# A change to a kernel

A Trainium2 kernel in raw Bass for eight cores. Each change is traced through the code before it is run; then its result is given, and at the end why.

## The inputs

From the reference program:

~~~python
kernel_name = 'mk_seq_preln_d1_jaxref_2048_7141a3'
~~~

The reference program's inputs, by name, type and shape, before any split over the cores:

~~~text
L0_attn_x: float32 [1, 16384, 2048]
L0_attn_W: float32 [2048, 2048]
L0_attn_lam_logit: float32 [4]
L0_attn_eta: float32 [4]
L0_attn_gamma: float32 [2048]
L0_attn_beta: float32 [2048]
L0_ffn_SU_ug: float32 [2048]
L0_ffn_SU_dp: float32 [8192]
L0_ffn_Wscale_ug: float32 [16384]
L0_ffn_Wscale_dp: float32 [2048]
L0_ffn_W_up: float32 [8192, 2048]
L0_ffn_W_gate: float32 [8192, 2048]
L0_ffn_W_down: float32 [2048, 8192]
~~~

## The kernel

This version passes the check below. Parts that the changes do not touch are left out, as marked.

~~~python
import numpy as np
import contextlib
import concourse.bass as bass
import concourse.mybir as mybir
from concourse.bass_utils import run_bass_kernel_spmd
F32 = mybir.dt.float32
BF16 = mybir.dt.bfloat16
AF = mybir.ActivationFunctionType
ALU = mybir.AluOpType
NCORE = 8
T = 2048
D = 2048
J = 8192
TC = T // 128
DC = D // 128
JC = J // 128
PREV = (NCORE - 1) * TC
NX = PREV + TC
NB = D // 64
NS = 4 * JC
EPS = 1e-5
# ... lines 22 to 28 stand in the diff
        tiles.append(("O", j))
# ... lines 30 to 32 left out
OWN_AT = [n for n, (kind, _) in enumerate(XTILES) if kind == "O"]
# ... lines 34 to 42 stand in the diff
    xown = nc.dram_tensor("xown", [T, D], F32, kind="ExternalInput")
    wzT = nc.dram_tensor("wzT", [D, D], F32, kind="ExternalInput")
    wug = nc.dram_tensor("wug", [2 * JC, 128, DC * 128], F32, kind="ExternalInput")
    wdn = nc.dram_tensor("wdn", [NB, 128, JC * 64], F32, kind="ExternalInput")
# ... lines 47 to 50 left out
    gammain = nc.dram_tensor("gammain", [1, D], F32, kind="ExternalInput")
    betain = nc.dram_tensor("betain", [1, D], F32, kind="ExternalInput")
# ... lines 53 to 55 left out
    v_dram = nc.dram_tensor("v_dram", [4, 128, JC, 512], BF16, kind="Internal")
    wdh_dram = nc.dram_tensor("wdh_dram", [NB, 128, JC, 64], BF16, kind="Internal")
    top = contextlib.ExitStack()
    def sem(name):
        return top.enter_context(nc.semaphore(name))
    def sb(name, shape, dt=F32):
        return top.enter_context(nc.sbuf_tensor(name, shape, dt))
    def ps(stack, name, shape, dt=F32):
        return stack.enter_context(nc.psum_tensor(name, shape, dt))
# ... lines 65 to 67 left out
    s_p = [sem(f"s_p{i}") for i in range(RING)]
    s_o = [sem("s_o0"), sem("s_o1")]
# ... lines 70 to 79 stand in the diff
    s_x2 = [sem(f"s_x2{i}") for i in range(8)]
    s_y = [sem(f"s_y{i}") for i in range(8)]
    pe_x = sem("pe_x")
    pe_xt = sem("pe_xt")
    pe_z = sem("pe_z")
    pe_cl = sem("pe_cl")
    pe_h = sem("pe_h")
    pe_ut = sem("pe_ut")
    pe_uh = sem("pe_uh")
    pe_gate = sem("pe_gate")
    pe_up = sem("pe_up")
# ... lines 91 to 99 left out
    dv_clm = sem("dv_clm")
    dv_hbn = sem("dv_hbn")
    dv_hmv = sem("dv_hmv")
    dv_hg = sem("dv_hg")
    dv_x2 = sem("dv_x2")
    dv_ut = sem("dv_ut")
    dv_uh = sem("dv_uh")
    dv_bu = sem("dv_bu")
    dv_v = sem("dv_v")
# ... lines 109 to 115 left out
    ac_ex = sem("ac_ex")
# ... lines 117 to 128 stand in the diff
    gp_rs = sem("gp_rs")
    gp_w4 = sem("gp_w4")
    gp_xb = sem("gp_xb")
# ... lines 132 to 134 left out
    h128_s = cpc_s[:, 0:128]
    i128b_s = cpc_s[:, 128:256]
    lnl = sb("lnl", [128, 5])
    nhalf = sb("nhalf", [128, 2])
# ... lines 139 to 146 stand in the diff
    mv = sb("mv", [128, 2 * NX])
    rs = sb("rs", [128, 4])
    rso = sb("rso", [128, TC])
    veps = sb("veps", [128, 2])
    bst = [sb(f"bst{i}", [128, 24]) for i in range(3)]
    vscT = sb("vscT", [128, JC])
# ... lines 153 to 161 stand in the diff
    xb = at("xb", [128, D], BF16, 124 * K)
    z = [at(f"z{j}", [128, D], BF16, (128 + 4 * j) * K) for j in range(TC)]
# ... lines 164 to 174 left out
    dec = [at(f"dec{k}", [128, 128], F32, (148 + k) * K) for k in range(4)]
    cpa_s = at("cpa_s", [128, 10 + PREV], F32, 152 * K)
# ... lines 177 to 218 stand in the diff
        col = 64 + 16 * ("sum", "ssq", "m2", "sqm", "var", "veps", "hrs", "xrs", "nb").index(name) + j
        return mv[:, col:col + 1]
    def wr_mov(i, k):
        return wr[i][:, :].rearrange("p (b c d) -> p b c d", b=8, c=4)[:, :, k, :]
    def wh_product(n, part):
# ... lines 224 to 232 stand in the diff
            pe.wait_ge(s_p[i % RING], 16 * (i // RING + 1))
# ... lines 234 to 237 left out
            pe.matmul(pp[:, 64:68], ones[:, :], w8b[i % 8][:, 4:8],
                      start=False, stop=(i == PREV - 1)).then_inc(pe_x, 1)
        def own_transposes(j, half):
            pe.wait_ge(ac_xb, j + 1)
            if 2 * j + half:
                pe.wait_ge(ac_xt, 2 * j + half)
            for c in range(8 * half, 8 * half + 8):
                ins = pe.transpose(pt[:, (c % 8) * 128:(c % 8 + 1) * 128],
                                   xb[:, c * 128:(c + 1) * 128], i128b_s)
            ins.then_inc(pe_xt, 1)
# ... lines 248 to 290 left out
        for s in range(4):
            for c in range(DC):
                ins = pe.matmul(pcl[s][0:68, :], pppad[:, c * 68:(c + 1) * 68],
# ... lines 294 to 346 stand in the diff
                return
# ... lines 348 to 350 left out
                pe.wait_ge(ac_wh, m - 1)
# ... lines 352 to 393 stand in the diff
                if dq == 0 and quad % 2 == 0:
                    pe.wait_ge(s_vp[quad // 2], 16 * (tb + 1))
                pe.wait_ge(s_wr[n % 8], 16 * (n // 8 + 1))
                for k in range(4):
                    c = quad * 4 + k
                    for t in range(4):
                        ins = pe.matmul(pd[grp % 2][t][:, :],
                                        vb[tb % 2][:, c * 512 + t * 128:c * 512 + (t + 1) * 128],
                                        wr_mov(n % 8, k), start=(c == 0), stop=(c == JC - 1))
                ins.then_inc(pe_q, 1)
    def dve_program(dv):
        steps = [0]
        def step(ins):
            steps[0] += 1
            ins.then_inc(dv_step, 1)
# ... lines 409 to 449 left out
        for n, (kind, i) in enumerate(XTILES):
# ... lines 451 to 460 left out
            ins.then_inc(dv_bn, 1)
# ... lines 462 to 466 left out
        dv.wait_ge(pe_x, PREV)
        dv.tensor_copy(csum[:, :], pp[:, 64:68]).then_inc(dv_cs, 1)
        dv.wait_ge(dv_cs, 1)
        dv.tensor_sub(pppad[:, :].rearrange("p (c m) -> p c m", m=68)[:, :, 64:68],
                      pp[:, 0:64].rearrange("p (c k) -> p c k", k=4),
                      csum[:, :].rearrange("p (o k) -> p o k", o=1).broadcast_to([128, DC, 4])
                      ).then_inc(dv_pp, 1)
# ... lines 474 to 521 stand in the diff
        def wh_op(b, k):
            lvl, sub = k // 2, k % 2
            src = (win, wbp, wbq, wbp, wbq, wbp)[lvl]
            dst = (wbp, wbq, wbp, wbq, wbp, wbf[b % 2])[lvl]
            lo, hi = halves(src, 1 << lvl)
            out = halves(dst, 1 << lvl)[sub]
            if sub == 0:
                if lvl == 0:
                    dv.wait_ge(s_wdn, 16 * (b + 1))
                if lvl == 5 and b >= 2:
                    dv.wait_ge(pe_wh, 8 * (b - 1))
                if b or lvl:
                    dv.wait_ge(dv_bf, 12 * b + 2 * lvl)
                dv.tensor_add(out, lo, hi).then_inc(dv_bf, 1)
            elif lvl == 0:
                dv.tensor_sub(out, lo, hi).then_inc(dv_raw, 1)
                dv.wait_ge(dv_raw, b + 1)
                dv.sem_inc(dv_bf, 1)
            elif lvl == 5:
                dv.tensor_sub(out, lo, hi).then_inc(dv_wh, 1)
                dv.wait_ge(dv_wh, b + 1)
                dv.sem_inc(dv_bf, 1)
# ... lines 544 to 577 stand in the diff
                for k in ((0,), (1,), (2, 3, 4), (5, 6, 7), (8, 9, 10, 11))[m % 5]:
                    wh_op(m // 5, k)
        dv.wait_ge(s_wsd, 16)
        for grp in range(16):
            dq = grp % 4
            dv.wait_ge(pe_q, 16 * (grp + 1))
            for t in range(4):
# ... lines 585 to 587 left out
                dv.tensor_mul(ye[t][:, :], pd[grp % 2][t][:, :],
                              wsd_b[:, dq * 512:(dq + 1) * 512]).then_inc(dv_t, 1)
# ... lines 590 to 594 left out
    def act_program(ac):
        ac.dma_start(out=cpa_s[:, :], in_=cpain[:, :]).then_inc(s_lam, 16)
        ac.dma_start(out=cpc_s[:, :], in_=cpcin[:, :]).then_inc(s_const, 16)
        ac.dma_start(out=cpb_s[:, :], in_=cpbin[:, :]).then_inc(s_const, 16)
        ac.dma_start(out=ex_s[:, :], in_=exin[:, :]).then_inc(s_const, 16)
# ... lines 600 to 629 left out
        def own_z(j, q):
# ... lines 631 to 635 left out
            ac.activation(z[j][:, q * 512:(q + 1) * 512], pz[m % 2][:, :], AF.Identity,
                          scale=rso[:, j:j + 1]).then_inc(ac_z, 1)
        for j in range(TC):
# ... lines 639 to 644 left out
                own_z(j - 1, 3)
# ... lines 646 to 686 stand in the diff
            if m is None:
                return
            b, i = m // 8, m % 8
            ac.wait_ge(pe_wh, m + 1)
            if b >= 2 and i == 0:
# ... lines 692 to 729 stand in the diff
            if n >= 8:
                ac.wait_ge(s_y[n % 8], 16 * (n // 8))
# ... lines 732 to 738 stand in the diff
            tb, dq, t = n // 16, n // 4 % 4, n % 4
            r = (tb * 4 + t) * 128
            ac.wait_ge(dv_y, n + 1)
            ac.dma_start(out=yout[r:r + 128, dq * 512:(dq + 1) * 512],
                         in_=xe[n % 8][:, :]).then_inc(s_y[n % 8], 16)
# ... lines 744 to 747 left out
        for i in range(8):
# ... lines 749 to 786 stand in the diff
                         ).then_inc(s_vp[p], 16)
        def load_wr(n):
            dq, quad = n // 16 % 4, n % 16
# ... lines 790 to 830 stand in the diff
            tb, q = n // 64, n % 64
            sy.wait_ge(pe_q, n - 7)
            load_wr(n)
            if tb < 3 and q >= 16 and q % 4 == 0 and q < 48:
                if tb and q == 16:
                    sy.wait_ge(pe_q, 64 * tb)
                load_v(tb + 1, (q - 16) // 4)
    def pool_program(gp):
        steps = [0]
        def step(ins):
            steps[0] += 1
            ins.then_inc(gp_step, 1)
# ... lines 843 to 863 left out
        for p in range(NX // 2):
# ... lines 865 to 871 left out
            for n in (2 * p, 2 * p + 1):
                if XTILES[n][0] == "O":
                    j = XTILES[n][1]
                    gp.tensor_scalar(rso[:, j:j + 1], r[:, n % 2:n % 2 + 1], -1.0, 1.0, ALU.mult,
                                     ALU.mult).then_inc(gp_rs, 1)
# ... lines 877 to 880 left out
                if i >= 8:
                    gp.wait_ge(pe_x, i - 7)
# ... lines 883 to 885 left out
                gp.tensor_scalar(w8b[i % 8][:, 4:8], w8b[i % 8][:, 0:4], mv[:, 2 * n:2 * n + 1],
                                 1.0, ALU.mult, ALU.mult).then_inc(gp_w4, 1)
                if i >= 3 and i + RING - 3 < PREV:
# ... lines 889 to 907 stand in the diff
            wait_step()
            step(gp.tensor_tensor(stat("sqm", j), stat("m2", j), stat("m2", j), ALU.mult))
# ... lines 910 to 912 left out
            step(gp.tensor_tensor(stat("xrs", j), stat("var", j), nhalf[:, 0:1], ALU.pow))
# ... lines 914 to 926 stand in the diff
                gp.wait_ge(ac_wh, 8 * (b + 1))
                gp.dma_start(out=wdh_dram[b, :, :, :].rearrange("q c d -> q (c d)"),
# ... lines 929 to 936 stand in the diff
# ... lines 937 to 969 left out
    wug = np.ascontiguousarray(np.stack([by_j(W_up), by_j(W_gate)], axis=1)
                               ).reshape(2 * JC, 128, DC * 128)
    wdn = np.ascontiguousarray(W_down.reshape(NB, 64, JC, 128).transpose(0, 3, 2, 1)
                               ).reshape(NB, 128, JC * 64)
# ... lines 974 to 1013 left out
~~~

## The check

Each version is built for the chip and then run in the instruction-level simulator with its race detector on. The run must end, and the outputs must be finite and agree with the reference within bounds. A version can fail by a data race, a semaphore race, a deadlock, NaN or inf, wrong values, a read of memory that it has not written, or a refusal by the build. The simulator fills memory that was never written with NaN and refuses most reads of bytes that still belong to an earlier tile. The race detector takes semaphore waits and drains, with what follows from them, as order. Queue order serves between TensorE's matmuls and transposes, except in the row-tile case below; on another engine it does not order a compute instruction's write after an earlier compute instruction's read, whatever the distance. It also counts as data races, when nothing orders them, two engines on one PSUM bank and 32-partition quadrant, reads included; two matmuls from different row tiles of one tiling mode into one bank and quadrant; and two Pool instructions in which different Q7 cores both read or both write the same 16 partitions, the cores being counted from each operand's start partition. A wait on an engine's compute instruction covers its earlier compute instructions. Most reads of SBUF or PSUM bytes last written under another tensor's name are refused, padding included.

## Change 1, to the kernel above

~~~diff
--- before.py
+++ after.py
@@ -22,7 +22,7 @@
 SCALE = 64.0
 RING = 11
 FAR = 5.0e5
-WH0 = 8
+WH0 = 32
 def tile_order():
     tiles = []
     for j in range(TC):
@@ -34,9 +34,37 @@
 PREV_AT = [n for n, (kind, _) in enumerate(XTILES) if kind == "P"]
 PERIOD = 7
 Z_BY = [0, 0, 10, 20, 30, 40, 50, 58]
-SLOTS = [(0, 0), (0, 1), (1, 0), (1, 1), (0, 2), (1, 2), (0, 3), (1, 3)]
-SLOTS += [(jc, g) for jc in range(2, JC) for g in range(4)]
-LAST_SLOT = [max(n for n, s in enumerate(SLOTS) if s[0] == jc) for jc in range(JC)]
+def slot_order():
+    slots, visit_of = [], []
+    visits = []
+    def block(jcs, groups):
+        first = len(visits)
+        visits.extend(jcs)
+        for g in groups:
+            for i, jc in enumerate(jcs):
+                slots.append((jc, g))
+                visit_of.append(first + i)
+    for jc in range(8):
+        block([jc], [0])
+    block([8, 9, 10, 11], [0, 1])
+    block([12, 13, 14, 15], [0, 1, 2])
+    block([0, 1], [1, 2, 3])
+    for jc in range(2, 8):
+        block([jc], [1, 2, 3])
+    for jc in range(8, 12):
+        block([jc], [2, 3])
+        block([jc + 4], [3])
+    for jc in range(16, JC):
+        block([jc], [0, 1, 2, 3])
+    return slots, visit_of, visits
+SLOTS, VISIT_OF, VISITS = slot_order()
+LAST_SLOT = [max(n for n, v in enumerate(VISIT_OF) if v == w) for w in range(len(VISITS))]
+SLOT_OF = {s: n for n, s in enumerate(SLOTS)}
+H_AT = {7: 7, 8: 13, 9: 19, 10: 26, 11: 40, 12: 44, 13: 57, 14: 63, 15: 70}
+T_AT = {1: 23, 2: 61, 3: 99}
+U_AT = {1: 31, 2: 69, 3: 107}
+SQ_AT = {5: 6, 6: 12, 7: 19, 8: 25, 9: 30, 10: 37, 11: 56, 12: 70, 13: 73, 14: 77, 15: 94}
+XH_AT = {5: 9, 6: 15, 7: 21, 8: 28, 9: 33, 10: 40, 11: 59, 12: 72, 13: 75, 14: 79, 15: 97}
 def build_nc():
     nc = bass.Bass("TRN2", target_bir_lowering=False)
     xfull = nc.dram_tensor("xfull", [PREV * 128, D], F32, kind="ExternalInput")
@@ -70,10 +98,10 @@
     s_gb = sem("s_gb")
     s_x = [sem(f"s_x{i}") for i in range(3)]
     s_x2st = [sem(f"s_x2st{i}") for i in range(3)]
-    s_wst = [sem(f"s_wst{i}") for i in range(3)]
+    s_wc = [sem(f"s_wc{i}") for i in range(4)]
     s_wdn = sem("s_wdn")
     s_wdh = [sem("s_wdh0"), sem("s_wdh1")]
-    s_vst = [sem("s_vst0"), sem("s_vst1")]
+    s_vst = [sem(f"s_vst{i}") for i in range(4)]
     s_vp = [sem(f"s_vp{i}") for i in range(8)]
     s_wr = [sem(f"s_wr{i}") for i in range(8)]
     s_wsd = sem("s_wsd")
@@ -117,12 +145,12 @@
     ac_xb = sem("ac_xb")
     ac_xt = sem("ac_xt")
     ac_z = sem("ac_z")
+    ac_h = sem("ac_h")
     ac_sq = sem("ac_sq")
     ac_xh = sem("ac_xh")
     ac_ut = sem("ac_ut")
     ac_uh = sem("ac_uh")
     ac_sil = sem("ac_sil")
-    ac_wc = sem("ac_wc")
     ac_wh = sem("ac_wh")
     gp_lam = sem("gp_lam")
     gp_step = sem("gp_step")
@@ -139,8 +167,6 @@
     bmat = sb("bmat", [128, 128], BF16)
     amat = sb("amat", [68, T], BF16)
     clpad = sb("clpad", [128, 132], BF16)
-    pppad = sb("pppad", [128, DC * 68], BF16)
-    ew = sb("ew", [128, 4 * PREV])
     ones = sb("ones", [128, 128], BF16)
     csum = sb("csum", [128, 4])
     w8b = [sb(f"w8b{i}", [128, 8], BF16) for i in range(8)]
@@ -153,9 +179,12 @@
     wsgT = sb("wsgT", [128, JC])
     suT = sb("suT", [128, DC])
     K = 1024
-    arena = nc.sbuf_base
+    arena = nc.sbuf_base + 4096
     def at(name, shape, dt, off):
         return nc.alloc_sbuf_tensor_at(name, shape, dt, offset=arena + off)
+    ew = at("ew", [128, 4 * PREV], F32, -4096)
+    pppad = at("pppad", [128, DC * 68], BF16, -4096 + 16 * PREV)
+    silb = [at(f"silb{i}", [128, 512], F32, -4096 + 2048 * i) for i in range(2)]
     wz = at("wz", [128, DC * D], BF16, 0)
     ring = [at(f"ring{i}", [128, D], BF16, (64 + 4 * i) * K) for i in range(RING)]
     xo = [at(f"xo{i}", [128, D], F32, (108 + 8 * i) * K) for i in range(2)]
@@ -177,42 +206,54 @@
     lam_s = cpa_s[:, 0:10]
     expo_s = cpa_s[:, 10:10 + PREV]
     uT_s = at("uT_s", [128, DC * T], BF16, 0)
-    hg = at("hg", [128, D], F32, 64 * K)
-    xt = [at(f"xt{i}", [128, D], F32, (72 + 8 * i) * K) for i in range(3)]
+    xt3 = [at("xt0", [128, D], F32, 72 * K), at("xt1", [128, D], F32, 64 * K),
+           at("xt2", [128, D], F32, 48 * K)]
+    xt14 = at("xt14", [128, D], F32, 168 * K)
+    hs = [at(f"hs{i}", [128, D], F32, (80 + 8 * i) * K) for i in range(2)]
     xh = [at(f"xh{i}", [128, D], BF16, (96 + 4 * i) * K) for i in range(4)]
     gam_b = at("gam_b", [128, D], F32, 112 * K)
     bet_b = at("bet_b", [128, D], F32, 120 * K)
-    ubf = at("ubf", [128, DC * 512], BF16, 128 * K)
     clm = at("clm", [68, D], BF16, 192 * K)
+    ubf3 = at("ubf3", [128, DC * 512], BF16, 176 * K)
     win = at("win", [128, JC * 64], F32, 64 * K)
     wbp = at("wbp", [128, JC * 64], BF16, 80 * K)
     wbq = at("wbq", [128, JC * 64], BF16, 88 * K)
     wbf = [at(f"wbf{i}", [128, JC * 64], BF16, (96 + 8 * i) * K) for i in range(2)]
     who = [at(f"who{i}", [128, JC * 64], BF16, (112 + 8 * i) * K) for i in range(2)]
-    wst = [at(f"wst{i}", [128, DC * 128], F32, (144 + 8 * i) * K) for i in range(3)]
-    wcb = [at(f"wcb{i}", [128, DC * 128], BF16, (168 + 4 * i) * K) for i in range(4)]
-    vch = [at(f"vch{i}", [128, T], BF16, (184 + 4 * i) * K) for i in range(2)]
-    silb = [at(f"silb{i}", [128, 512], F32, (192 + 2 * i) * K) for i in range(2)]
+    wcb = [at(f"wcb{i}", [128, 2 * DC * 128], BF16, (128 + 8 * i) * K) for i in range(4)]
+    wcb_3 = at("wcb_3", [128, 2 * DC * 128], BF16, 56 * K)
+    vch = [at(f"vch{i}", [128, 512], BF16, (160 + i) * K) for i in range(4)]
+    vch_0 = [at(f"vch_0{i}", [128, 512], BF16, (32 + i) * K) for i in range(4)]
     vb = [at(f"vb{i}", [128, JC * 512], BF16, (64 - 64 * i) * K) for i in range(2)]
-    wr = [at(f"wr{i}", [128, 8 * 4 * 64], BF16, (128 + 4 * i) * K) for i in range(8)]
-    xe = [at(f"xe{i}", [128, 512], F32, (160 + 2 * i) * K) for i in range(8)]
-    ye = [at(f"ye{i}", [128, 512], F32, (176 + 2 * i) * K) for i in range(4)]
-    wsd_b = at("wsd_b", [128, D], F32, 184 * K)
+    wr = [at(f"wr{i}", [128, 8 * 4 * 64], BF16, (164 + 4 * i) * K) for i in range(8)]
+    xe = [at(f"xe{i}", [128, 512], F32, (128 + 2 * i) * K) for i in range(8)]
+    ye = [at(f"ye{i}", [128, 512], F32, (144 + 2 * i) * K) for i in range(4)]
+    wsd_b = at("wsd_b", [128, D], F32, 152 * K)
     with contextlib.ExitStack() as st:
         pp = ps(st, "pp", [128, 512])
         pt = ps(st, "pt", [128, 1024], BF16)
         pz = [ps(st, f"pz{i}", [128, 512]) for i in range(2)]
-        pcl = [ps(st, f"pcl{i}", [128, 512]) for i in range(4)]
+        pcl_b = [ps(st, f"pcl{i}", [128, 512]) for i in range(4)]
+    pcl = [pcl_b[2], pcl_b[3], pcl_b[0], pcl_b[1]]
     with contextlib.ExitStack() as st:
-        put = [ps(st, f"put{i}", [128, 1024], BF16) for i in range(2)]
-        ph = [ps(st, f"ph{i}", [128, 1024]) for i in range(3)]
+        put = [ps(st, f"put{i}", [128, 1024], BF16) for i in range(8)]
     with contextlib.ExitStack() as st:
         bank = [ps(st, f"bank{i}", [128, 512]) for i in range(8)]
-    puh = [bank[0], bank[1]]
+    pg = [bank[2], bank[4]]
+    pu = [bank[3], bank[5]]
+    ph = [bank[6], bank[7]]
     pw = [bank[0], bank[1]]
-    pg = [bank[6], bank[2], bank[4]]
-    pu = [bank[7], bank[3], bank[5]]
-    pd = [[bank[0], bank[1], bank[2], bank[3]], [bank[4], bank[5], bank[6], bank[7]]]
+    pd = [[bank[0], bank[1], bank[6], bank[7]], [bank[2], bank[3], bank[4], bank[5]]]
+    def u_bank(g, i):
+        return (0, 1, 6, 7)[i % 4] if g == 0 else i % 2
+    def u_of(g, c):
+        return uT_s[:, (16 * g + c) * 512:(16 * g + c + 1) * 512]
+    def xt(j):
+        return xt14 if j == 14 else xt3[j % 3]
+    def wcb_of(v):
+        return wcb_3 if v == 3 else wcb[v % 4]
+    def vch_of(n):
+        return vch_0[n] if n < 4 else vch[n % 4]
     def hmv(j):
         return mv[:, 2 * j:2 * j + 2]
     def stat(name, j):
@@ -224,9 +265,9 @@
         b, k = (n - 7 - WH0) // 5, (n - 7 - WH0) % 5
         return 8 * b + 2 * k + part if 0 <= b < NB and k < 4 else None
     def ut_done(g, p):
-        return (16 * g + 2 * p + 2, 0) if g < 3 else (48 + 2 * (p // 2 + 1), 2 * ((p + 1) // 2))
+        return (16 * g + 2 * p - 6, 8) if g else (2 * (p // 2 + 1), 2 * ((p + 1) // 2))
     def uh_done(g, c):
-        return (16 * g + c + 1, 0) if g < 3 else (48 + c // 2 + 1, (c + 1) // 2)
+        return (16 * g + c - 7, 8) if g else (c // 2 + 1, (c + 1) // 2)
     def pe_program(pe):
         def prev_sums(n):
             i = XTILES[n][1]
@@ -294,53 +335,58 @@
                                 wz[:, c * D + s * 512:c * D + (s + 1) * 512], start=False,
                                 stop=(c == DC - 1))
             ins.then_inc(pe_cl, 1)
-        def h_half(n):
-            j, hh = n // 2, n % 2
-            if n < 2:
-                pe.wait_ge(dv_clm, 2 * hh + 2)
-            if n == 1 or n == 2:
-                pe.wait_ge(dv_clm, 4)
-            if n >= 3:
-                pe.wait_ge(dv_hg, n - 2)
-            for s in range(2):
-                e = slice(hh * 1024 + s * 512, hh * 1024 + (s + 1) * 512)
-                q = slice(s * 512, (s + 1) * 512)
-                pe.matmul(ph[n % 3][:, q], bmat[:, :], z[j][:, e], start=True, stop=False)
-                ins = pe.matmul(ph[n % 3][:, q], amat[:, j * 128:(j + 1) * 128], clm[:, e],
-                                start=False, stop=True)
-            ins.then_inc(pe_h, 1)
-        def u_evacuated(done, sems):
-            for want, s in zip(done, sems):
+        def h_part(j, q):
+            m = 4 * j + q
+            if j == 0:
+                pe.wait_ge(dv_clm, q + 1)
+            if m >= 2:
+                pe.wait_ge(ac_h, m - 1)
+            if j == 5 and q < 2:
+                uh_evacuated(uh_done(0, DC - 1))
+            e = slice(q * 512, (q + 1) * 512)
+            pe.matmul(ph[m % 2][:, :], bmat[:, :], z[j][:, e], start=True, stop=False)
+            pe.matmul(ph[m % 2][:, :], amat[:, j * 128:(j + 1) * 128], clm[:, e],
+                      start=False, stop=True).then_inc(pe_h, 1)
+        def u_evacuated(done):
+            for want, sm in zip(done, (ac_ut, dv_ut)):
                 if want:
-                    pe.wait_ge(s, want)
+                    pe.wait_ge(sm, want)
+        def uh_evacuated(done):
+            for want, sm in zip(done, (ac_uh, dv_uh)):
+                if want:
+                    pe.wait_ge(sm, want)
         def u_transposes(g, p):
             pe.wait_ge(ac_xh, 4 * g + 4)
-            if p >= 2:
-                u_evacuated(ut_done(g, p - 2), (ac_ut, dv_ut))
-            elif g:
-                u_evacuated(uh_done(g - 1, DC - 2 + p), (ac_uh, dv_uh))
+            if g == 0 and p in (2, 3):
+                pe.wait_ge(ac_h, 20)
+            if g and p < 2:
+                uh_evacuated(uh_done(g - 1, DC - 2 + p))
+            back = 2 if g else 4
+            if p >= back:
+                u_evacuated(ut_done(g, p - back))
             for c in (2 * p, 2 * p + 1):
                 for t in range(4):
                     q = (c % 2) * 512 + t * 128
-                    ins = pe.transpose(put[p % 2][:, q:q + 128], xh[t][:, c * 128:(c + 1) * 128],
-                                       i128b_s)
+                    ins = pe.transpose(put[u_bank(g, p)][:, q:q + 128],
+                                       xh[t][:, c * 128:(c + 1) * 128], i128b_s)
             ins.then_inc(pe_ut, 1)
         def u_hadamard(g, c):
-            u_evacuated(ut_done(g, max(c // 2, 6 + c if c < 2 else 0)), (ac_ut, dv_ut))
-            if c >= 2:
-                u_evacuated(uh_done(g, c - 2), (ac_uh, dv_uh))
-            u0 = c * T + g * 512
-            pe.matmul(puh[c % 2][:, :], h128_s, uT_s[:, u0:u0 + 512],
+            back = 2 if g else 4
+            u_evacuated(ut_done(g, max(c // 2, 8 - back + c if c < back else 0)))
+            if c >= back:
+                uh_evacuated(uh_done(g, c - back))
+            pe.matmul(bank[u_bank(g, c)][:, :], h128_s, u_of(g, c),
                       start=True, stop=True).then_inc(pe_uh, 1)
-        for n in range(2 * TC):
-            h_half(n)
-            g = (n - 12) // 8
-            if n % 8 == 4 and n >= 12:
-                for p in range(8):
-                    u_transposes(g, p)
-            if n % 8 == 6 and n >= 14:
-                for c in range(DC):
-                    u_hadamard((n - 14) // 8, c)
+        for j in range(5):
+            for q in range(4):
+                h_part(j, q)
+        for p in range(8):
+            u_transposes(0, p)
+        for c in range(DC):
+            u_hadamard(0, c)
+        for j in (5, 6):
+            for q in range(4):
+                h_part(j, q)
         def wh_matmul(n, part):
             m = wh_product(n, part)
             if m is None:
@@ -352,42 +398,42 @@
             pe.matmul(pw[part][:, :], h128_s, wbf[b % 2][:, i * 512:(i + 1) * 512],
                       start=True, stop=True).then_inc(pe_wh, 1)
         def beside(n, quarter):
-            if n == 2:
-                u_transposes(3, 2 * quarter)
-                u_transposes(3, 2 * quarter + 1)
-            elif n == 3:
-                for c in range(4 * quarter, 4 * quarter + 4):
-                    u_hadamard(3, c)
-            elif quarter % 2:
+            k = 4 * n + quarter
+            for j, first in H_AT.items():
+                if first <= k < first + 4:
+                    h_part(j, k - first)
+            for g in (1, 2, 3):
+                if T_AT[g] <= k < T_AT[g] + 8:
+                    u_transposes(g, k - T_AT[g])
+                if U_AT[g] <= k < U_AT[g] + 8:
+                    u_hadamard(g, 2 * (k - U_AT[g]))
+                    u_hadamard(g, 2 * (k - U_AT[g]) + 1)
+            if quarter % 2:
                 wh_matmul(n, quarter // 2)
-        def ug_products(out, w, g, n, part, done):
+        def ug_products(out, w, i, g, n, part, done):
             for c in range(DC):
-                ins = pe.matmul(out[:, :], wcb[w][:, c * 128:(c + 1) * 128],
-                                uT_s[:, c * T + g * 512:c * T + (g + 1) * 512],
-                                start=(c == 0), stop=(c == DC - 1))
+                ins = pe.matmul(out[:, :], w[:, (16 * i + c) * 128:(16 * i + c + 1) * 128],
+                                u_of(g, c), start=(c == 0), stop=(c == DC - 1))
                 if c == 7:
                     beside(n, 2 * part)
             ins.then_inc(done, 1)
             beside(n, 2 * part + 1)
         for n, (jc, g) in enumerate(SLOTS):
-            r, w = n % 3, 2 * (jc % 2)
-            pe.wait_ge(ac_wc, 4 * jc + 4)
-            if n < 8:
-                pe.wait_ge(dv_bu, 8 * (g + 1))
-            if n < 3:
-                pe.wait_ge(dv_hg, 30 + n)
-            else:
-                pe.wait_ge(dv_v, n - 2)
-            ug_products(pg[r], w + 1, g, n, 0, pe_gate)
-            ug_products(pu[r], w, g, n, 1, pe_up)
+            v = VISIT_OF[n]
+            pe.wait_ge(s_wc[v % 4], 32 * (v // 4 + 1))
+            pe.wait_ge(dv_bu, 8 * (g + 1))
+            if n >= 2:
+                pe.wait_ge(ac_sil, n - 1)
+            ug_products(pg[n % 2], wcb_of(v), 1, g, n, 0, pe_gate)
+            if n >= 2:
+                pe.wait_ge(dv_v, n - 1)
+            ug_products(pu[n % 2], wcb_of(v), 0, g, n, 1, pe_up)
         pe.wait_ge(ac_wh, 8 * NB)
         for grp in range(16):
             tb, dq = grp // 4, grp % 4
-            if grp == 0:
-                pe.wait_ge(dv_v, NS - 2)
-            elif grp == 1:
+            if grp == 1:
                 pe.wait_ge(dv_v, NS)
-            else:
+            elif grp:
                 pe.wait_ge(dv_t, 4 * (grp - 1))
             for quad in range(16):
                 n = grp * 16 + quad
@@ -474,48 +520,59 @@
         for s in range(4):
             dv.wait_ge(pe_cl, s + 1)
             dv.tensor_copy(clm[:, s * 512:(s + 1) * 512], pcl[s][0:68, :]).then_inc(dv_clm, 1)
-        def u_butterfly(g, k):
-            lvl, sub = k // 2, k % 2
-            own = uT_s[:, :].rearrange("p (c t) -> p c t", t=T)[:, :, g * 512:(g + 1) * 512]
-            tmp = ubf[:, :].rearrange("p (c t) -> p c t", t=512)
-            src, dst = (own, tmp) if lvl % 2 == 0 else (tmp, own)
-            d = 1 << lvl
-            lo, hi = [src.rearrange("p (a two d) t -> p a two d t", two=2, d=d)[:, :, i, :, :]
-                      for i in range(2)]
-            out = dst.rearrange("p (a two d) t -> p a two d t", two=2, d=d)[:, :, sub, :, :]
-            if k == 0:
-                for want, s in zip(uh_done(g, DC - 1), (ac_uh, dv_uh)):
-                    if want:
-                        dv.wait_ge(s, want)
-            if sub == 0 and (g or k):
-                dv.wait_ge(dv_bu, 8 * g + k)
-            (dv.tensor_sub if sub else dv.tensor_add)(out, lo, hi).then_inc(dv_bu, 1)
-        for j in range(TC):
-            for hh in range(2):
-                dv.wait_ge(pe_h, 2 * j + hh + 1)
-                for s in range(2):
-                    i = 2 * hh + s
-                    ins = dv.bn_stats(bst[j % 2][:, 6 * i:6 * i + 6],
-                                      ph[(2 * j + hh) % 3][:, s * 512:(s + 1) * 512])
+        def u_butterfly(g, first, last):
+            own = uT_s[:, g * 8192:(g + 1) * 8192].rearrange("p (c t) -> p c t", t=512)
+            other = uT_s[:, (g + 1) * 8192:(g + 2) * 8192] if g < 3 else ubf3[:, :]
+            tmp = other.rearrange("p (c t) -> p c t", t=512)
+            for k in range(first, last):
+                lvl, sub = k // 2, k % 2
+                src, dst = (own, tmp) if lvl % 2 == 0 else (tmp, own)
+                d = 1 << lvl
+                lo, hi = [src.rearrange("p (a two d) t -> p a two d t", two=2, d=d)[:, :, i, :, :]
+                          for i in range(2)]
+                out = dst.rearrange("p (a two d) t -> p a two d t", two=2, d=d)[:, :, sub, :, :]
+                if k == 0:
+                    for want, sm in zip(uh_done(g, DC - 1), (ac_uh, dv_uh)):
+                        dv.wait_ge(sm, want)
+                    if g == 1:
+                        for i in range(4):
+                            dv.wait_ge(s_vst[i], 16)
+                    if g == 2:
+                        dv.wait_ge(s_x2st[2], 16 * 4)
+                if sub == 0 and (g or k):
+                    dv.wait_ge(dv_bu, 8 * g + k)
+                (dv.tensor_sub if sub else dv.tensor_add)(out, lo, hi).then_inc(dv_bu, 1)
+        def h_sums(j):
+            for q in range(4):
+                dv.wait_ge(ac_h, 4 * j + q + 1)
+                ins = dv.bn_stats(bst[j % 2][:, 6 * q:6 * q + 6],
+                                  hs[j % 2][:, q * 512:(q + 1) * 512])
             ins.then_inc(dv_hbn, 1)
             dv.wait_ge(dv_hbn, j + 1)
             dv.bn_aggr(hmv(j), bst[j % 2][:, :]).then_inc(dv_hmv, 1)
+        def x2_of(j):
             if j == 0:
                 dv.wait_ge(s_gb, 32)
             dv.wait_ge(dv_hmv, j + 1)
-            for hh in range(2):
-                half = slice(hh * 1024, (hh + 1) * 1024)
-                dv.scalar_tensor_tensor(hg[:, half], ph[(2 * j + hh) % 3][:, :], hmv(j)[:, 0:1],
-                                        gam_b[:, half], ALU.subtract, ALU.mult).then_inc(dv_hg, 1)
+            dv.scalar_tensor_tensor(hs[j % 2][:, :], hs[j % 2][:, :], hmv(j)[:, 0:1],
+                                    gam_b[:, :], ALU.subtract, ALU.mult).then_inc(dv_hg, 1)
             dv.wait_ge(gp_hrs, j + 1)
             dv.wait_ge(gp_xb, j + 1)
-            dv.wait_ge(dv_hg, 2 * j + 2)
-            dv.scalar_tensor_tensor(xt[j % 3][:, :], hg[:, :], stat("hrs", j), xt[j % 3][:, :],
+            dv.wait_ge(dv_hg, j + 1)
+            dv.scalar_tensor_tensor(xt(j)[:, :], hs[j % 2][:, :], stat("hrs", j), xt(j)[:, :],
                                     ALU.mult, ALU.add, accum_out=stat("sum", j)).then_inc(dv_x2, 1)
-            g, part = (j - 6) // 4, (j - 6) % 4
-            if g >= 0 and part < 2:
-                for k in range(4 * part, 4 * part + 4):
-                    u_butterfly(g, k)
+        for j in range(5):
+            h_sums(j)
+            x2_of(j)
+        for p in range(1, 8, 2):
+            dv.wait_ge(pe_ut, p + 1)
+            for c in (2 * p, 2 * p + 1):
+                dv.tensor_scalar(u_of(0, c), put[u_bank(0, p)][:, (c % 2) * 512:(c % 2 + 1) * 512],
+                                 suT[:, c:c + 1], None, ALU.mult).then_inc(dv_ut, 1)
+        for c in range(1, DC, 2):
+            dv.wait_ge(pe_uh, c + 1)
+            dv.tensor_copy(u_of(0, c), bank[u_bank(0, c)][:, :]).then_inc(dv_uh, 1)
+        u_butterfly(0, 0, 8)
         def halves(buf, dist):
             vv = buf[:, :].rearrange("p (g two q) -> p g two q", two=2, q=dist * 64)
             return vv[:, :, 0, :], vv[:, :, 1, :]
@@ -544,34 +601,73 @@
             else:
                 dv.tensor_sub(out, lo, hi).then_inc(dv_bf, 1)
         def v_of(n):
-            jc, g = SLOTS[n]
-            r = n % 3
+            jc, r = SLOTS[n][0], n % 2
             dv.wait_ge(ac_sil, n + 1)
             dv.wait_ge(pe_up, n + 1)
-            if jc >= 2 and g == 0:
-                dv.wait_ge(s_vst[jc % 2], 16 * (jc // 2))
-            dv.scalar_tensor_tensor(vch[jc % 2][:, g * 512:(g + 1) * 512], pu[r][:, :],
-                                    vscT[:, jc:jc + 1], silb[n % 2][:, :],
-                                    ALU.mult, ALU.mult).then_inc(dv_v, 1)
-        for n in range(2):
+            if n == 4:
+                dv.wait_ge(pe_h, 36)
+            if n >= 8:
+                dv.wait_ge(s_vst[n % 4], 16 * (n // 4))
+            dv.scalar_tensor_tensor(vch_of(n)[:, :], pu[r][:, :], vscT[:, jc:jc + 1],
+                                    silb[n % 2][:, :], ALU.mult, ALU.mult).then_inc(dv_v, 1)
+        h_sums(5)
+        x2_of(5)
+        v_of(0)
+        h_sums(6)
+        x2_of(6)
+        v_of(1)
+        h_sums(7)
+        v_of(2)
+        x2_of(7)
+        v_of(3)
+        h_sums(8)
+        v_of(4)
+        x2_of(8)
+        v_of(5)
+        h_sums(9)
+        x2_of(9)
+        v_of(6)
+        h_sums(10)
+        v_of(7)
+        x2_of(10)
+        v_of(8)
+        u_butterfly(1, 0, 2)
+        v_of(9)
+        u_butterfly(1, 2, 5)
+        v_of(10)
+        u_butterfly(1, 5, 8)
+        v_of(11)
+        h_sums(11)
+        v_of(12)
+        x2_of(11)
+        v_of(13)
+        h_sums(12)
+        x2_of(12)
+        v_of(14)
+        h_sums(13)
+        v_of(15)
+        x2_of(13)
+        v_of(16)
+        h_sums(14)
+        x2_of(14)
+        v_of(17)
+        v_of(18)
+        u_butterfly(2, 0, 3)
+        v_of(19)
+        u_butterfly(2, 3, 5)
+        v_of(20)
+        u_butterfly(2, 5, 8)
+        v_of(21)
+        h_sums(15)
+        x2_of(15)
+        for n in range(22, 28):
             v_of(n)
-        for p in range(1, 8, 2):
-            dv.wait_ge(pe_ut, 24 + p + 1)
-            for c in (2 * p, 2 * p + 1):
-                dv.tensor_scalar(uT_s[:, c * T + 1536:c * T + 2048],
-                                 put[1][:, (c % 2) * 512:(c % 2 + 1) * 512],
-                                 suT[:, c:c + 1], None, ALU.mult).then_inc(dv_ut, 1)
-        v_of(2)
-        for c in range(1, DC, 2):
-            dv.wait_ge(pe_uh, 48 + c + 1)
-            dv.tensor_copy(uT_s[:, c * T + 1536:c * T + 2048], puh[1][:, :]).then_inc(dv_uh, 1)
-        v_of(3)
-        for k in range(4):
-            u_butterfly(3, k)
-        v_of(4)
-        for k in range(4, 8):
-            u_butterfly(3, k)
-        for n in range(5, NS):
+        u_butterfly(3, 0, 3)
+        v_of(28)
+        u_butterfly(3, 3, 5)
+        v_of(29)
+        u_butterfly(3, 5, 8)
+        for n in range(30, NS):
             v_of(n)
             m = n - WH0
             if 0 <= m // 5 < NB:
@@ -646,41 +742,38 @@
             for q in range(3):
                 own_z(j, q)
         own_z(TC - 1, 3)
+        def h_out(j, q):
+            ac.wait_ge(pe_h, 4 * j + q + 1)
+            if j >= 2:
+                ac.wait_ge(dv_x2, j - 1)
+            ac.copy(hs[j % 2][:, q * 512:(q + 1) * 512],
+                    ph[(4 * j + q) % 2][:, :]).then_inc(ac_h, 1)
         def u_turned(g, p):
             ac.wait_ge(pe_ut, 8 * g + p + 1)
+            if g:
+                ac.wait_ge(dv_bu, 8 * g)
             for c in (2 * p, 2 * p + 1):
-                ac.activation(uT_s[:, c * T + g * 512:c * T + (g + 1) * 512],
-                              put[p % 2][:, (c % 2) * 512:(c % 2 + 1) * 512], AF.Identity,
-                              scale=suT[:, c:c + 1]).then_inc(ac_ut, 1)
+                ac.activation(u_of(g, c), put[u_bank(g, p)][:, (c % 2) * 512:(c % 2 + 1) * 512],
+                              AF.Identity, scale=suT[:, c:c + 1]).then_inc(ac_ut, 1)
         def u_out(g, c):
             ac.wait_ge(pe_uh, 16 * g + c + 1)
-            ac.copy(uT_s[:, c * T + g * 512:c * T + (g + 1) * 512],
-                    puh[c % 2][:, :]).then_inc(ac_uh, 1)
+            ac.copy(u_of(g, c), bank[u_bank(g, c)][:, :]).then_inc(ac_uh, 1)
         def square(j):
             ac.wait_ge(dv_x2, j + 1)
-            ac.activation(z[j][:, :], xt[j % 3][:, :], AF.Square,
+            if j >= 4:
+                ac.wait_ge(pe_ut, 8 * (j // 4))
+            ac.activation(xh[j % 4][:, :], xt(j)[:, :], AF.Square,
                           accum_out=stat("ssq", j)).then_inc(ac_sq, 1)
         def normalize(j):
             ac.wait_ge(gp_nb, j + 1)
-            ac.activation(xh[j % 4][:, :], xt[j % 3][:, :], AF.Identity, bias=stat("nb", j),
+            ac.activation(xh[j % 4][:, :], xt(j)[:, :], AF.Identity, bias=stat("nb", j),
                           scale=stat("xrs", j)).then_inc(ac_xh, 1)
-        def cast(jc, part):
-            i, h = 2 * jc + part // 2, part % 2
-            ac.wait_ge(s_wst[i % 3], 16 * (i // 3 + 1))
-            if jc < 2:
-                ac.wait_ge(pe_h, 28)
-            else:
-                ac.wait_ge(pe_up, LAST_SLOT[jc - 2] + 1)
-            ac.copy(wcb[i % 4][:, h * 1024:(h + 1) * 1024],
-                    wst[i % 3][:, h * 1024:(h + 1) * 1024]).then_inc(ac_wc, 1)
         def silu(n):
             ac.wait_ge(pe_gate, n + 1)
-            if n < 2:
-                ac.wait_ge(pe_h, 2 * TC)
-            else:
+            if n >= 2:
                 ac.wait_ge(dv_v, n - 1)
             jc = SLOTS[n][0]
-            ac.activation(silb[n % 2][:, :], pg[n % 3][:, :], AF.Silu,
+            ac.activation(silb[n % 2][:, :], pg[n % 2][:, :], AF.Silu,
                           scale=wsgT[:, jc:jc + 1]).then_inc(ac_sil, 1)
         def wh_out(n, part):
             m = wh_product(n, part)
@@ -692,38 +785,54 @@
                 ac.wait_ge(s_wdh[b % 2], 16 * (b // 2))
             ac.mul(who[b % 2][:, i * 512:(i + 1) * 512], pw[part][:, :],
                    1.0 / float(np.sqrt(J))).then_inc(ac_wh, 1)
-        for j in range(TC):
-            square(j)
-            if j >= 4 and j % 4 == 0:
-                for p in range(8):
-                    u_turned(j // 4 - 1, p)
-            if j >= 5 and j % 4 == 1:
-                for c in range(DC):
-                    u_out(j // 4 - 1, c)
-            if j == TC - 2:
-                for part in range(4):
-                    cast(0, part)
-            if j == TC - 1:
-                silu(0)
-                for part in range(4):
-                    cast(1, part)
-            normalize(j)
-        silu(1)
+        def h_chunk(j):
+            for q in range(4):
+                h_out(j, q)
+        h_chunk(0)
+        h_chunk(1)
+        square(0)
+        h_chunk(2)
+        normalize(0)
+        square(1)
+        h_chunk(3)
+        normalize(1)
+        square(2)
+        h_chunk(4)
+        normalize(2)
+        square(3)
+        normalize(3)
         for p in range(0, 8, 2):
-            u_turned(3, p)
-        silu(2)
+            u_turned(0, p)
         for c in range(0, DC, 2):
-            u_out(3, c)
-        for n in range(3, NS):
-            jc, g = SLOTS[n]
+            u_out(0, c)
+        square(4)
+        h_chunk(5)
+        normalize(4)
+        h_chunk(6)
+        def beside(n, quarter):
+            k = 4 * n + quarter
+            for j, first in H_AT.items():
+                if first <= k < first + 4:
+                    h_out(j, k - first)
+            for g in (1, 2, 3):
+                if T_AT[g] <= k < T_AT[g] + 8:
+                    u_turned(g, k - T_AT[g])
+                if U_AT[g] <= k < U_AT[g] + 8:
+                    u_out(g, 2 * (k - U_AT[g]))
+                    u_out(g, 2 * (k - U_AT[g]) + 1)
+            if quarter % 2:
+                wh_out(n, quarter // 2)
+            for j, at_k in SQ_AT.items():
+                if at_k == k:
+                    square(j)
+            for j, at_k in XH_AT.items():
+                if at_k == k:
+                    normalize(j)
+        for n in range(NS):
+            beside(n, 0)
             silu(n)
-            wh_out(n, 0)
-            if n in (6, 7):
-                cast(2, 2 * (n - 6))
-                cast(2, 2 * (n - 6) + 1)
-            elif n >= 8 and jc + 1 < JC:
-                cast(jc + 1, g)
-            wh_out(n, 1)
+            for quarter in (1, 2, 3):
+                beside(n, quarter)
         def load_x2(n):
             tb, dq, t = n // 16, n // 4 % 4, n % 4
             r = (tb * 4 + t) * 128
@@ -732,7 +841,6 @@
             ac.dma_start(out=xe[n % 8][:, :],
                          in_=x2_dram[r:r + 128, dq * 512:(dq + 1) * 512]).then_inc(s_x2[n % 8], 16)
         ac.wait_ge(pe_up, NS)
-        ac.wait_ge(ac_wc, NS)
         for n in range(8):
             load_x2(n)
         for n in range(64):
@@ -749,38 +857,28 @@
             ac.wait_ge(s_y[i], 16 * 8)
     def sp_program(sy):
         for j in range(TC):
-            if j:
-                sy.wait_ge(ac_xb, j)
+            if j >= 2:
+                sy.wait_ge(ac_xb, j - 1)
             sy.dma_start(out=xo[j % 2][:, :],
                          in_=xown[j * 128:(j + 1) * 128, :]).then_inc(s_o[j % 2], 16)
         def load_x(j):
-            sy.dma_start(out=xt[j % 3][:, :],
+            sy.dma_start(out=xt(j)[:, :],
                          in_=xown[j * 128:(j + 1) * 128, :]).then_inc(s_x[j % 3], 16)
-        def load_w(i):
-            if i >= 3:
-                sy.wait_ge(ac_wc, 2 * (i - 2))
-            sy.dma_start(out=wst[i % 3][:, :], in_=wug[i, :, :]).then_inc(s_wst[i % 3], 16)
-        last = PREV - 1
-        sy.wait_ge(s_p[last % RING], 16 * (last // RING + 1))
-        sy.wait_ge(pe_x, PREV - 2)
-        sy.wait_ge(pe_xt, 2 * TC)
-        load_x(0)
-        sy.dma_start(out=gam_b[:, :], in_=gammain[0:1, :].broadcast_to([128, D])).then_inc(s_gb, 16)
-        sy.dma_start(out=bet_b[:, :], in_=betain[0:1, :].broadcast_to([128, D])).then_inc(s_gb, 16)
-        load_x(1)
-        load_x(2)
-        for j in range(TC):
+        def store_x2(j):
             sy.wait_ge(dv_x2, j + 1)
             sy.dma_start(out=x2_dram[j * 128:(j + 1) * 128, :],
-                         in_=xt[j % 3][:, :]).then_inc(s_x2st[j % 3], 16)
-            if j + 3 < TC:
-                sy.wait_ge(s_x2st[j % 3], 16 * (j // 3 + 1))
-                sy.wait_ge(ac_xh, j + 1)
-                load_x(j + 3)
-            if j == TC - 4:
-                sy.wait_ge(pe_h, 20)
-                for i in range(3):
-                    load_w(i)
+                         in_=xt(j)[:, :]).then_inc(s_x2st[j % 3], 16)
+        def reload_x(j):
+            sy.wait_ge(s_x2st[j % 3], 16 * (j // 3))
+            sy.wait_ge(ac_xh, j - 2)
+            load_x(j)
+        def store_v(n):
+            jc, g = SLOTS[n]
+            sy.wait_ge(dv_v, n + 1)
+            sy.dma_start(out=v_dram[g, :, jc, :], in_=vch_of(n)[:, :]).then_inc(s_vst[n % 4], 16)
+        def stored_v(n):
+            for i in range(4):
+                sy.wait_ge(s_vst[i], 16 * ((n - i) // 4 + 1))
         def load_v(tb, p):
             sy.dma_start(out=vb[tb % 2][:, p * 4096:(p + 1) * 4096],
                          in_=v_dram[tb, :, p * 8:(p + 1) * 8, :].rearrange("q c t -> q (c t)")
@@ -790,41 +888,76 @@
             sy.dma_start(out=wr[n % 8][:, :].rearrange("q (b k) -> q b k", b=8),
                          in_=wdh_dram[dq * 8:(dq + 1) * 8, :, quad * 4:(quad + 1) * 4, :]
                          .rearrange("b q c d -> q b (c d)")).then_inc(s_wr[n % 8], 16)
-        load_w(3)
-        for i in range(3):
-            sy.wait_ge(s_x2st[i], 16 * (6 if i == 0 else 5))
-        sy.wait_ge(ac_xh, TC)
-        sy.dma_start(out=win[:, :], in_=wdn[0, :, :]).then_inc(s_wdn, 16)
-        for n in range(NS):
-            if n >= 2 and n % 2 == 0 and n // 2 + 3 < 2 * JC:
-                load_w(n // 2 + 3)
+        last = PREV - 1
+        sy.wait_ge(s_p[last % RING], 16 * (last // RING + 1))
+        sy.wait_ge(pe_x, PREV - 2)
+        sy.wait_ge(pe_xt, 2 * TC)
+        load_x(0)
+        sy.dma_start(out=gam_b[:, :], in_=gammain[0:1, :].broadcast_to([128, D])).then_inc(s_gb, 16)
+        sy.dma_start(out=bet_b[:, :], in_=betain[0:1, :].broadcast_to([128, D])).then_inc(s_gb, 16)
+        sy.wait_ge(pe_x, PREV)
+        load_x(1)
+        sy.wait_ge(pe_cl, 4)
+        load_x(2)
+        for j in range(6):
+            store_x2(j)
+            reload_x(j + 3)
+        store_v(0)
+        store_x2(6)
+        store_v(1)
+        reload_x(9)
+        store_v(2)
+        store_x2(7)
+        store_v(3)
+        reload_x(10)
+        store_v(4)
+        store_x2(8)
+        store_v(5)
+        reload_x(11)
+        store_x2(9)
+        store_v(6)
+        reload_x(12)
+        store_v(7)
+        store_x2(10)
+        store_v(8)
+        reload_x(13)
+        sy.wait_ge(pe_h, 48)
+        load_x(14)
+        for n in range(9, 14):
+            store_v(n)
+        store_x2(11)
+        store_v(14)
+        store_x2(12)
+        store_v(15)
+        store_x2(13)
+        store_v(16)
+        reload_x(15)
+        store_x2(14)
+        for n in range(17, 22):
+            store_v(n)
+        store_x2(15)
+        for n in range(22, NS):
+            store_v(n)
+            if n == 27:
+                sy.wait_ge(s_x2st[0], 16 * 6)
+                sy.wait_ge(s_x2st[1], 16 * 5)
+                sy.wait_ge(ac_xh, TC)
+                sy.dma_start(out=win[:, :], in_=wdn[0, :, :]).then_inc(s_wdn, 16)
             m = n - WH0
             if m >= 0 and m % 5 == 2 and m // 5 + 1 < NB:
                 sy.wait_ge(dv_raw, m // 5 + 1)
                 sy.dma_start(out=win[:, :], in_=wdn[m // 5 + 1, :, :]).then_inc(s_wdn, 16)
-            if n == 182:
+            if n == 202:
                 sy.wait_ge(s_wdh[0], 16 * NB // 2)
                 sy.wait_ge(s_wdh[1], 16 * NB // 2)
-                for m in range(4):
-                    load_wr(m)
-            if n >= 184 and n % 8 == 0:
-                p = (n - 184) // 8
-                if p < 5:
-                    sy.wait_ge(s_vst[0], 16 * 20)
-                    sy.wait_ge(s_vst[1], 16 * 20)
-                    load_v(0, p)
-            if n == 208 or n == 240:
-                p = 5 if n == 208 else 6
-                sy.wait_ge(s_vst[0], 16 * 4 * (p + 1))
-                sy.wait_ge(s_vst[1], 16 * 4 * (p + 1))
+                for i in range(8):
+                    load_wr(i)
+            if 206 <= n <= 230 and n % 4 == 2:
+                p = (n - 206) // 4
+                stored_v(SLOT_OF[(8 * p + 7, 0)])
                 load_v(0, p)
-        sy.wait_ge(ac_wc, NS)
-        for m in range(4, 8):
-            load_wr(m)
-        sy.wait_ge(s_vst[0], 16 * 32)
-        sy.wait_ge(s_vst[1], 16 * 32)
+        stored_v(NS - 1)
         load_v(0, 7)
-        sy.wait_ge(dv_v, NS)
         sy.wait_ge(ac_sil, NS)
         sy.dma_start(out=wsd_b[:, :], in_=wsdpin[0:1, :].broadcast_to([128, D])).then_inc(s_wsd, 16)
         for n in range(8, 256):
@@ -889,19 +1022,14 @@
                     load_prev(i + RING - 3)
         def add_beta(j):
             gp.wait_ge(s_x[j % 3], 16 * (j // 3 + 1))
-            gp.tensor_tensor(xt[j % 3][:, :], xt[j % 3][:, :], bet_b[:, :],
-                             ALU.add).then_inc(gp_xb, 1)
-        gp.wait_ge(s_gb, 32)
-        add_beta(0)
-        add_beta(1)
-        for j in range(TC):
+            gp.tensor_tensor(xt(j)[:, :], xt(j)[:, :], bet_b[:, :], ALU.add).then_inc(gp_xb, 1)
+        def h_deviation(j):
             gp.wait_ge(dv_hmv, j + 1)
             step(gp.tensor_scalar(stat("veps", j), hmv(j)[:, 1:2], EPS, 1.0, ALU.add, ALU.mult))
             wait_step()
             gp.tensor_tensor(stat("hrs", j), stat("veps", j), nhalf[:, 0:1],
                              ALU.pow).then_inc(gp_hrs, 1)
-            if j + 2 < TC:
-                add_beta(j + 2)
+        def x2_deviation(j):
             gp.wait_ge(ac_sq, j + 1)
             step(gp.tensor_scalar(stat("m2", j), stat("sum", j), 1.0 / D, 1.0, ALU.mult, ALU.mult))
             step(gp.tensor_scalar(stat("var", j), stat("ssq", j), 1.0 / D, EPS, ALU.mult, ALU.add))
@@ -914,13 +1042,81 @@
             wait_step()
             gp.tensor_scalar(stat("nb", j), stat("m2", j), stat("xrs", j), -1.0, ALU.mult,
                              ALU.mult).then_inc(gp_nb, 1)
+        def load_w(v):
+            if v == 0 or v == 1:
+                gp.wait_ge(pe_h, 8 * v + 8)
+            elif v == 2:
+                gp.wait_ge(pe_h, 24)
+            elif v == 3:
+                gp.wait_ge(pe_cl, 4)
+            else:
+                gp.wait_ge(pe_up, LAST_SLOT[v - 4] + 1)
+            if v == 7:
+                gp.wait_ge(pe_h, 32)
+            for i in range(2):
+                gp.dma_start(out=wcb_of(v)[:, i * 2048:(i + 1) * 2048],
+                             in_=wug[2 * VISITS[v] + i, :, :]).then_inc(s_wc[v % 4], 16)
+        gp.wait_ge(s_gb, 32)
+        add_beta(0)
+        for j in range(4):
+            h_deviation(j)
+            add_beta(j + 1)
+            x2_deviation(j)
+        load_w(0)
+        load_w(1)
+        load_w(3)
+        h_deviation(4)
+        add_beta(5)
+        x2_deviation(4)
+        load_w(2)
+        h_deviation(5)
+        add_beta(6)
+        load_w(4)
+        x2_deviation(5)
+        h_deviation(6)
+        add_beta(7)
+        load_w(5)
+        x2_deviation(6)
+        h_deviation(7)
+        add_beta(8)
+        load_w(6)
+        x2_deviation(7)
+        h_deviation(8)
+        add_beta(9)
+        load_w(7)
+        load_w(8)
+        x2_deviation(8)
+        h_deviation(9)
+        add_beta(10)
+        load_w(9)
+        x2_deviation(9)
+        h_deviation(10)
+        load_w(10)
+        load_w(11)
+        x2_deviation(10)
+        add_beta(11)
+        h_deviation(11)
+        load_w(12)
+        add_beta(12)
+        load_w(13)
+        x2_deviation(11)
+        h_deviation(12)
+        add_beta(13)
+        load_w(14)
+        h_deviation(13)
+        add_beta(14)
+        load_w(15)
+        h_deviation(14)
+        x2_deviation(12)
+        x2_deviation(13)
+        x2_deviation(14)
+        add_beta(15)
+        h_deviation(15)
+        x2_deviation(15)
         for n in range(NS):
-            jc, g = SLOTS[n]
-            if n == LAST_SLOT[jc]:
-                gp.wait_ge(dv_v, n + 1)
-                gp.dma_start(out=v_dram[:, :, jc, :].rearrange("b q t -> q b t"),
-                             in_=vch[jc % 2][:, :].rearrange("q (b t) -> q b t", b=4)
-                             ).then_inc(s_vst[jc % 2], 16)
+            v = VISIT_OF[n] + 4
+            if n == LAST_SLOT[VISIT_OF[n]] and 16 <= v < len(VISITS):
+                load_w(v)
             m = n - 11 - WH0
             if m >= 0 and m % 5 == 0 and m // 5 < NB:
                 b = m // 5
@@ -929,8 +1125,8 @@
                              in_=who[b % 2][:, :]).then_inc(s_wdh[b % 2], 16)
         gp.wait_ge(s_wdh[0], 16 * NB // 2)
         gp.wait_ge(s_wdh[1], 16 * NB // 2)
-        gp.wait_ge(s_vst[0], 16 * 32)
-        gp.wait_ge(s_vst[1], 16 * 32)
+        for i in range(4):
+            gp.wait_ge(s_vst[i], 16 * NS // 4)
     blk = top.enter_context(nc.Block())
     blk.tensor(pe_program)
     blk.vector(dve_program)
~~~

### Trace

1. The hunks, in diff order.
 - WH0 goes from 8 to 32. `slot_order` rewrites SLOTS and VISITS, and the tables H_AT, T_AT, U_AT, SQ_AT and XH_AT give positions k = 4n + quarter.
 - Semaphores: `s_wc` has four, `s_vst` has four, `ac_h` is added, and `s_wst` and `ac_wc` are gone.
 - SBUF: the arena starts 4096 bytes later, with `ew`, `pppad` and `silb` below it. `xt3`, `xt14`, `hs`, `ubf3`, `wcb_3` and `vch_0` are new; `wcb`, `vch`, `wr`, `xe`, `ye` and `wsd_b` move.
 - PSUM: `pcl` is permuted, `put` has eight banks, and `ph`, `pg`, `pu`, `pd` are reassigned.
 - PE: `h_part` by quarter, and u transposes and Hadamards placed through `beside`.
 - DVE: `h_sums`, `x2_of` and `u_butterfly` interleaved with `v_of`.
 - ACT: `h_out`, a `square` that writes `xh`, and `beside` on the same k.
 - SP: stores of v per slot, and reloads of x in a new order. Pool: casting loads of `wcb`, and deviations interleaved.

2. Space below the arena. `ew` takes 16*112 = 1792 bytes and `pppad` 16*68*2 = 2176, so they span -4096 to -128. The two `silb` tiles take 4096 and end at 0. The removed fixed tensors had 3968 bytes, so the arena's top rises by 128 bytes. The highest offset printed, 196K (`clm`, `wr`), equals the earlier highest. The remaining fixed tensors are partly left out, so no total can be formed.

3. PSUM handover. `pp`, `pt`, `pz`, `pcl_b` occupy banks 0, 1, 2-3 and 4-7. `pcl[0]` and `pcl[1]` are banks 6 and 7, where `ph` starts. Can `h_part(0, 0)` overwrite an unread bank 6? `pe.wait_ge(dv_clm, q + 1)` orders it after the copy out of `pcl[0]`, and q=1 does the same for bank 7.

4. Weight loads over z. `wcb[0]` at 128K covers z0 and z1, guarded by `pe_h` 8; `wcb[1]` covers z2 and z3 with 16; `wcb[2]` covers z4 and z5 with 24; `wcb[3]`, first used at v=7, covers z6 and z7 with 32. `wcb_3` at 56K lies in `wz` and waits `pe_cl` 4. The F32 to BF16 cast is issued from Pool, and the Trainium skill's DMA page allows casting only there. These loads are legal and ordered.

5. The opening of PE and ACT. For g = 0, `back` is 4 and banks 0, 1, 6, 7 serve the transposes. p=2 and p=3 wait `ac_h` 20, which ACT reaches after `h_chunk(4)`. ACT takes p = 0, 2, 4, 6 and DVE takes p = 1, 3, 5, 7, two increments each. After group 0, `ac_ut` = 8, `dv_ut` = 8, `pe_ut` = 8.

6. `square` now writes `xh[j % 4]` and not `z[j]`. That is a write into the buffer the transposes read, so for `j >= 4` a wait of ACT on PE is needed; the code has `ac.wait_ge(pe_ut, 8 * (j // 4))`. For j = 4..7 the value is 8, already met by group 0. For j = 8 the value is 16, that is, all eight transposes of group 1.

7. Where does ACT meet `square(8)`? SQ_AT[8] = 25, so n = 6, quarter 1. T_AT[1] = 23, so `u_turned(1, p)` stands at k = 23 + p for p = 0..7, ending at k = 30. Within `beside`, `u_turned` precedes `square`. On reaching `square(8)` ACT has therefore evacuated p = 0, 1, 2 of group 1: `ac_ut` = 8 + 6 = 14. The evacuations of p = 3..7 are behind `square(8)` in ACT's own stream.

8. Can PE complete group 1 without them? In `u_transposes`, `back = 2 if g else 4`, and for p >= 2 it calls `u_evacuated(ut_done(g, p - back))`. `ut_done(1, p)` is (16 + 2p - 6, 8).
 - p=2 needs `ac_ut` 10, p=3 needs 12, p=4 needs `ut_done(1, 2)` = 14. All are met.
 - p=5 needs `ut_done(1, 3)` = (16, 8). `ac_ut` stands at 14.
 `pe_ut` reaches 8 + 5 = 13 with p = 0..4 and stops there. ACT waits for 16.

9. Could another engine raise `ac_ut` or `pe_ut`? Only `u_turned` increments `ac_ut`, and only `u_transposes` increments `pe_ut`. DVE's evacuation loop covers group 0 only and feeds `dv_ut`. PE's program reaches p=5 at k = 28, in program order, so nothing later can release it. The cycle closes: ACT `square(8)` waits for PE p = 5..7, and PE p = 5 waits for ACT `u_turned(1, 3)` behind `square(8)`.

10. Is the point reached at all? ACT needs `silu(6)` first, hence gate products up to slot 6, which PE issues at k = 24 and 25. Earlier groups of `ac_xh` hold: normalize(7) is at k = 21, before the transposes' wait of `ac_xh` 8. Should some earlier wait stop the engines, the outcome would still be a hang.

11. Later suspicion: in `u_butterfly(1, ...)` DVE waits `s_vst[i]` >= 16 while stores 1 and 5 share `s_vst[1]`, and SP places no wait on `s_vst[1]` between them. DMA completion is not FIFO per issuing engine, by the DMA page, so a semaphore race is suggested. Is it met before the hang? That butterfly follows `v_of(8)`, which needs `silu(7)` and `silu(8)`. ACT is blocked in slot 6, so DVE halts at `v_of(7)`. That wait is never reached.

12. The same holds for `s_x[2]`. `load_x(14)` is issued with no wait on `s_x[2]`, but it follows `pe_h` 48, whose last part is at k = 43. PE is stopped at k = 28, so that load is not issued.

13. Ranking. The semaphore sharing in steps 11 and 12 lies behind slot 6. The cycle between `square(8)` at k = 25 and `u_transposes(1, 5)` at k = 28 is independent of timing, since both counts follow from program order. The forecast is a deadlock around slot 6 or 7.

Verdict before the run: it deadlocks (chance of passing: 3 in 100).

### Result

The version deadlocked.

~~~text
DeadlockException: Deadlock detected!
simulate(): machine quiescent with 5 timeline(s) still parked — deadlock:
  Core 0: ACT waits for PE, PE waits for ACT.
  Core 0: ACT is stuck at I-23217 (EventSemaphore, just before kernel.py:765): pe_ut (Sem172) is 13 and must be >= 16. PE I-4522 (Matmult, kernel.py:370) would add 1, but comes 13 instructions after I-4509, where PE is stuck; 18 more instructions would add to it.
  Core 0: PE is stuck at I-4509 (EventSemaphore, just before kernel.py:347): ac_h (Sem205) is 40 and must be >= 41. ACT I-23221 (TensorCopy, kernel.py:749) would add 1, but comes 4 instructions after I-23217, where ACT is stuck; 23 more instructions would add to it.
  Core 0: SP is stuck at I-25151 (EventSemaphore, just before kernel.py:865): ac_xh (Sem207) is 8 and must be >= 9. ACT I-23241 (Activation, kernel.py:769) would add 1, but comes 24 instructions after I-23217, where ACT is stuck; 7 more instructions would add to it.
  Core 0: DVE is stuck at I-20422 (EventSemaphore, just before kernel.py:562): gp_hrs (Sem217) is 9 and must be >= 10. PL I-27521 (TensorTensor, kernel.py:1030) would add 1, but comes 14 instructions after I-27507, where PL is stuck; 6 more instructions would add to it.
  Core 0: PL is stuck at I-27507 (EventSemaphore, just before kernel.py:1034): ac_sq (Sem206) is 8 and must be >= 9. ACT I-23218 (Activation, kernel.py:765) would add 1, but comes 1 instruction after I-23217, where ACT is stuck; 7 more instructions would add to it.
~~~

## Trying a fix

Steps 6 to 9 found it: `square(8)` holds `pe_ut` at 13 of 16. PE stops just ahead of step 8's wait, at `h_part(10, 2)`, `ac_h` 40 of 41. `SQ_AT[8]` must reach k = 30, `XH_AT[8]` follow. Steps 11 and 12's shared counts, `s_x2st[2]` likewise, get full or earlier-landing waits.

~~~diff
--- before.py
+++ after.py
@@ -64,6 +64,6 @@
 T_AT = {1: 23, 2: 61, 3: 99}
 U_AT = {1: 31, 2: 69, 3: 107}
-SQ_AT = {5: 6, 6: 12, 7: 19, 8: 25, 9: 30, 10: 37, 11: 56, 12: 70, 13: 73, 14: 77, 15: 94}
-XH_AT = {5: 9, 6: 15, 7: 21, 8: 28, 9: 33, 10: 40, 11: 59, 12: 72, 13: 75, 14: 79, 15: 97}
+SQ_AT = {5: 6, 6: 12, 7: 19, 8: 30, 9: 30, 10: 37, 11: 56, 12: 70, 13: 73, 14: 77, 15: 94}
+XH_AT = {5: 9, 6: 15, 7: 21, 8: 31, 9: 33, 10: 40, 11: 59, 12: 72, 13: 75, 14: 79, 15: 97}
 def build_nc():
     nc = bass.Bass("TRN2", target_bir_lowering=False)
@@ -537,5 +537,5 @@
                     if g == 1:
                         for i in range(4):
-                            dv.wait_ge(s_vst[i], 16)
+                            dv.wait_ge(s_vst[i], 16 * 2)
                     if g == 2:
                         dv.wait_ge(s_x2st[2], 16 * 4)
@@ -923,4 +923,5 @@
         reload_x(13)
         sy.wait_ge(pe_h, 48)
+        sy.wait_ge(s_x[2], 16 * 4)
         load_x(14)
         for n in range(9, 14):
@@ -933,4 +934,5 @@
         store_v(16)
         reload_x(15)
+        sy.wait_ge(s_x2st[2], 16 * 4)
         store_x2(14)
         for n in range(17, 22):
~~~

At k = 30 `u_turned(1, 7)` precedes `square(8)`, so `pe_ut` 16 is met; `h_out(10, q)` and the earlier evacuations are no longer behind it. `x2_of(9)`, which `v_of(6)` follows, still gets `square(8)` before `silu(8)`. The added waits name DMAs already issued or issued without the waiter. The risk is a later count or race that the hang hid, since slots above 6 have not yet run. Chance of passing: 77 in 100.

The patched version passed the check.

The run confirms that k = 30 for `square(8)` with k = 31 for `normalize(8)` ends the hang; a chip run was not made. This cures the cycle. The try's "must reach k = 30" is too strict: by the printed waits k = 28 is the first position that frees this cycle, since `u_turned(1, 5)` then brings `ac_ut` to 20, which `u_transposes(1, 7)` needs, and `h_out(10, q)` has passed what PE's `h_part(10, 3)` waits for. No run tried it. The three count waits were not tried alone. The patch gives up the earlier `square(8)`, and `reload_x(11)` waits for the later `normalize(8)`. For `s_x2st[2]`, a wait for 16 * 5 in `u_butterfly(2, ...)` is another place, untried.

## Why change 1 failed

A wait for at least a count ends only if its increments need nothing that the waiting engine issues later. Here `square(8)` at k = 25 waits for `pe_ut` 16, while PE, at 13, first needs `ac_h` 41 from ACT's own `h_out(10, 0)` at k = 26.

Before the change `square(j)` wrote `z[j]` with no wait on `pe_ut`, and `normalize(j)`, which writes `xh`, stood behind all eight `u_turned` calls. A chip would likely hang too, since the skill's overview page gives each engine its own instruction stream, synchronized by semaphores.

The trace in hindsight. The forecast of a deadlock was right, and steps 7 and 8 decided it.

Step 9 is false in "PE p = 5 waits for ACT `u_turned(1, 3)`", and step 13 repeats it. PE parks earlier at k = 28, in `h_part(10, 2)`; the named wait is a second closure behind it.

Step 11 is false in "DVE halts at `v_of(7)`". DVE stops in `x2_of(9)`, before `v_of(6)`.

Steps 11 and 12 rightly put the shared `s_vst[1]` and `s_x[2]` behind the hang. The patched version adds waits there, so its pass does not tell whether the detector would have reported them.

To carry over. When a change interleaves the work of two engines, check for each wait of one on the other that the waiting engine has already passed every position at which it must release the other engine's remaining steps. Include unrelated handshakes placed between them, such as `ac_h` here.
